# A change to a kernel

A Trainium2 kernel in raw Bass. Each change is traced through the code before it is run; then its result is given, and at the end why.

## The inputs

From the reference program:

~~~python
kernel_name = 'mk_flamingo_gated_d1_seqx_r4_ba1ed9'
~~~

The reference program's inputs, by name, type and shape:

~~~text
x: float32 [4, 512, 512]
fside_BxS2xS2_0: float32 [4, 512, 512]
ctx_1024: float32 [4, 512, 256]
g_xattn: float32 [1]
g_ffn: float32 [1]
L0_ffn_gate_w: float32 [16, 512]
L0_ffn_gate_b: float32 [16]
L0_ffn_w1_shared: float32 [512, 352]
L0_ffn_w2_shared: float32 [352, 512]
L0_ffn_w3_shared: float32 [512, 352]
L0_ffn_w1_routed: float32 [16, 512, 352]
L0_ffn_w2_routed: float32 [16, 352, 512]
L0_ffn_w3_routed: float32 [16, 512, 352]
~~~

## The kernel

This version passes the check below. Parts that the changes do not touch are left out, as marked.

~~~python
from contextlib import ExitStack
import concourse.bass as bass
from concourse import mybir
F32 = mybir.dt.float32
F32R = mybir.dt.float32r
BF16 = mybir.dt.bfloat16
I32 = mybir.dt.int32
U32 = mybir.dt.uint32
SIZE = {F32: 4, F32R: 4, BF16: 2, I32: 4, U32: 4}
ALU = mybir.AluOpType
ACT = mybir.ActivationFunctionType
AX = mybir.AxisListType
P = 128
TOPK = 4
QMAX = 127.0
Q_EPS = 1e-6
LN_EPS = 1e-5
ROUND = 1.5 * 2.0**23
ROWS = 4
def flamingo_moe(nc, x, w_gate_up, w_down, g_xattn, g_ffn, gate_w, gate_b, w1_shared, w2_shared,
                 w3_shared, w1_routed, w2_routed, w3_routed, out):
    B, S, D = x.shape
    I = w_down.shape[2]
    NE, _, H = w1_routed.shape
    TOK = B * S
    KC = D // P
    TT = TOK // P
    HSTEP = (H - P) // 2
    HC = [(0, HSTEP), (HSTEP, HSTEP), (2 * HSTEP, P)]
    assert S == ROWS * P and D == 4 * P and I == 2 * P and 2 * P < H < 3 * P and H % 2 == 0 and NE == 16
    TILES = (TOK * TOPK + NE * (P - 1)) // P
    CLEARS = 3 * (B - 1)
    CLEAR = (TILES + CLEARS - 1) // CLEARS
    REGION = P + TOK
    W13 = KC * 2 * H
    W2 = len(HC) * D
    ROW = D + NE
    LINEARS = {1: KC, 2: I // P}
    SCATTERS = ROWS * TOPK
    BE = ROWS * TOPK * NE
    x_rows = x.rearrange("b (r p) d -> b p r d", p=P)
    out_rows = out.rearrange("b (r p) d -> (b r) p d", p=P)
    dispatched = nc.dram_tensor("dispatched", [NE * REGION, ROW], F32, kind="Internal").ap()
    expert_out = nc.dram_tensor("expert_out", [CLEARS * CLEAR * P, D], F32, kind="Internal").ap()
    with ExitStack() as ctx:
        place = [(nc.sbuf_base + 31) // 32 * 32]
        def sb(name, shape, dt, at=None):
            n = SIZE[dt]
            for s in shape[1:]:
                n *= s
            where = place[0] if at is None else at
            if at is None:
                place[0] += (n + 31) // 32 * 32
            assert where + n <= nc.sbuf_usable_end, (name, where, n)
            return nc.alloc_sbuf_tensor_at(name, shape, dt, offset=where)
        def sem(name):
            return ctx.enter_context(nc.semaphore(name))
        bank = [ctx.enter_context(nc.psum_tensor(f"bank{i}", [P, 512], F32)) for i in range(8)]
# ... lines 59 to 83 left out
        onehot_all = sb("onehot_all", [P, TT * TOPK * NE], F32)
        row_all = sb("row_all", [P, TT * TOPK], F32)
# ... lines 86 to 158 left out
        shifted = sb("shifted", [P, TT * TOPK, NE], F32, at=shifted_at)
# ... lines 160 to 164 left out
        row_base = sb("row_base", [P, NE], F32)
        out_row_f = sb("out_row_f", [P, TT * TOPK], F32)
        out_row = sb("out_row", [P, TT * TOPK], U32)
# ... lines 168 to 205 left out
        def xn2_of(b):
            return xn2_last if b == B - 1 else xn2
        def acc_tile(t):
            return acc[:, bass.ds(t * D, D)]
        def ring13(half, slot_at, c, m):
            return half[:, bass.ds(slot_at + (c * 2 + m) * H, H)]
        def ring2(half, slot_at, c):
            return half[0:HC[c][1], bass.ds(slot_at + c * D, D)]
        STEPS = B + 3
        def parts(i):
            return i < B, 1 <= i <= B, 2 <= i <= B + 1, i >= 3
        block = ctx.enter_context(nc.Block())
        @block.sync
        def _(sp):
# ... lines 220 to 223 left out
            def load_batch(b):
                xb = x_rows[bass.ds(b, 1)].rearrange("a p r d -> (a p) r d")
                sp.dma_start(acc[:, bass.ds(b * ROWS * D, ROWS * D)].rearrange(
                    "p (r d) -> p r d", r=ROWS), xb).then_inc(s["x_loaded"], 16)
            def load_weights(b):
                src = w_gate_up[bass.ds(b, 1)].rearrange("a (r p) d -> p (a r) d", p=P)
                sp.dma_start(wa1[:, :, :], src).then_inc(s["wa1_loaded"], 16)
            def load_down(b):
                src = w_down[bass.ds(b, 1)].rearrange("a (r p) d -> p (a r) d", p=P)
                sp.dma_start(wa2[:, :, :], src).then_inc(s["wa2_loaded"], 16)
# ... lines 234 to 244 left out
            sp.dma_start(dispatched.rearrange("(e q) d -> q e d", e=NE)[0:P, :, :],
                         zero_rows[:, :].unsqueeze(1).to_broadcast([P, NE, ROW])).then_inc(
                             s["pads_written"], 16)
            sp.wait_ge(s["tables_ready"], 1)
# ... lines 249 to 251 left out
            def load_tile(t, k):
                row = sp.value_load(tab_row[0:1, bass.ds(t, 1)], min_val=0,
                                    max_val=NE * REGION - P)
                sp.dma_start(x_in[k][:, :], dispatched[bass.ds(row, P), :]).then_inc(tile_in[k], 16)
            def store_tile(t, k):
                sp.dma_start(expert_out[bass.ds(t * P, P), :], y_out[k][:, :]).then_inc(
                    y_stored[k], 16)
# ... lines 259 to 278 left out
            for k in range(2):
                sp.wait_ge(y_stored[k], 16 * ((TILES + 1 - k) // 2))
            sp.wait_ge(s["out_stored"], 16 * TT)
        @block.gpsimd
        def _(pool):
            g = nc.gpsimd
            own = [0]
            def done(ins):
                own[0] += 1
                ins.then_inc(s["pool_chain"], 1)
            def fence():
                pool.wait_ge(s["pool_chain"], own[0])
            def wait_alone():
                pool.nop(nofuse=True)
# ... lines 293 to 321 left out
            def load_hidden(m, w):
                pool.dma_start(raw13[:, :, m, :], w.rearrange("(c p) h -> p c h", p=P)).then_inc(
                    s[("raw1_in", "raw3_in")[m]], 16)
            def load_out(w2):
                pool.dma_start(raw2[0:HSTEP, 0:2, :], w2[0:2 * HSTEP, :].rearrange(
                    "(c p) n -> p c n", c=2)).then_inc(s["raw2_in"], 16)
                pool.dma_start(raw2[:, 2, :], w2[2 * HSTEP:H, :]).then_inc(s["raw2_in"], 16)
            def load_routed(e):
                def part(which):
                    w = {1: w1_routed, 3: w3_routed, 2: w2_routed}[which]
                    w = w[bass.ds(e, 1)].rearrange("a d h -> (a d) h")
                    load_out(w) if which == 2 else load_hidden(which // 2, w)
                return part
            def split_hidden(n, slot, m):
                hi, lo = (ring[:, slot * W13:(slot + 1) * W13].rearrange(
                    "p (c m h) -> p c m h", c=KC, m=2)[:, :, m, :] for ring in (ring13_hi, ring13_lo))
                pool.wait_ge(s[("hi1_in", "hi3_in")[m]], 16 * n + 16)
                g.tensor_tensor(lo, raw13[:, :, m, :], hi.bitcast(F32),
                                ALU.subtract).then_inc(s[("ready1", "ready3")[m]], 1)
            def fill(n, slot, free13, free2, load_next):
                raw_2 = raw2[:, :, :].rearrange("p c n -> p (c n)")
# ... lines 343 to 364 left out
                g.tensor_tensor(ring2_lo[:, at2:at2 + W2], raw_2,
                                ring2_hi[:, at2:at2 + W2].bitcast(F32),
                                ALU.subtract).then_inc(s["ready2"], 1)
                pool.wait_ge(s["ready2"], n + 1)
                wait_alone()
                load_next(2)
            def free():
                pass
# ... lines 373 to 375 left out
            def smoothed_weights(b, L):
                k = wide[L]
                pool.wait_ge(s[f"s_copied{L}"], b + 1)
                g.tensor_tensor(wa[L][:, :, :], wa[L][:, :, :],
                                s_row[L][:, :].unsqueeze(1).to_broadcast([P, ROWS, k]),
                                ALU.mult).then_inc(s[f"ws_ready{L}"], 1)
            def hidden_rows(b):
                pool.wait_ge(s["wsc_e1"], b + 1)
                pool.wait_ge(s["mm_e1"], ROWS * b + ROWS)
                for at, ready in ((0, "gate_half"), (I, "up_half")):
                    g.tensor_tensor(hid[:, :, at:at + I], hid[:, :, at:at + I],
                                    wscale1[:, at:at + I].unsqueeze(1).to_broadcast([P, ROWS, I]),
                                    ALU.mult).then_inc(s[ready], 1)
                pool.wait_ge(s["up_half"], b + 1)
                pool.wait_ge(s["silu_gate"], b + 1)
                g.tensor_tensor(xa2[:, :, :], hid[:, :, 0:I], hid[:, :, I:2 * I],
                                ALU.mult).then_inc(s["a_ready"], 1)
            def residual(b):
                for r in range(ROWS):
                    pool.wait_ge(s["mm_e2"], ROWS * b + r + 1)
                    t = b * ROWS + r
                    g.tensor_tensor(acc_tile(t), out2[r], acc_tile(t),
                                    ALU.add).then_inc(s["x1_done"], 1)
            def scatter(b, these):
                pool.wait_ge(s["rows_ready"], b + 1)
                for j in these:
                    g.indirect_dma_start(
                        out=dispatched, out_offset=bass.IndirectOffsetOnAxis(
                            ap=row_u[:, j:j + 1], axis=0),
                        in_=xn2_of(b)[:, j // TOPK, :], in_offset=None).then_inc(s["scattered"], 16)
# ... lines 406 to 424 left out
            pool.wait_ge(tile_in[0], 16)
            fill(2, 0, lambda: pool.wait_ge(s["sh_h"], TT), lambda: pool.wait_ge(s["sh_y"], TT),
                 load_routed(2))
            pool.wait_ge(s["tables_ready"], 1)
            def refill(n, slot, load_next):
                first = pool.value_load(tab_start[0:1, bass.ds(n - 2, 1)], min_val=0,
                                        max_val=TILES)
                fill(n, slot, lambda: pool.wait_ge(s["d_h"], first),
                     lambda: pool.wait_ge(s["d_y"], first), load_next)
# ... lines 434 to 437 left out
            def add_rows(k):
# ... lines 439 to 444 left out
                if k:
                    pool.wait_ge(s["gathered"], 16 * TT * k)
                for t in range(TT):
                    j = t * TOPK + k
                    g.indirect_dma_start(
                        out=acc_tile(t), out_offset=None, in_=expert_out,
                        in_offset=bass.IndirectOffsetOnAxis(ap=out_row[:, j:j + 1], axis=0),
                        compute_op=ALU.add).then_inc(
                            s["gathered"] if k < TOPK - 1 else last_gathered[t], 16)
                    if k == TOPK - 1 and t >= BEHIND:
                        store_out(t - BEHIND)
            BEHIND = 3
            def store_out(t):
                pool.wait_ge(last_gathered[t], 16)
                pool.dma_start(out_rows[t], acc_tile(t)).then_inc(s["out_stored"], 16)
            pool.wait_ge(s["out_rows_known"], 1)
            add_rows(0)
            refill(NE, 0, lambda which: None)
# ... lines 463 to 467 left out
        def _(pe):
# ... lines 469 to 475 left out
            def hidden(x_hi, x_lo, slot_at, into1, into3, chunks=range(KC)):
                outs = (into1[:, 0:H], into3[:, 0:H])
                for c in chunks:
                    for half, w, stop in ((x_hi, ring13_hi, False), (x_hi, ring13_lo, False),
                                          (x_lo, ring13_hi, True)):
                        for m in range(2):
                            last = mm(outs[m], half[:, c * P:(c + 1) * P],
                                      ring13(w, slot_at, c, m),
                                      start=(c == 0 and half is x_hi and w is ring13_hi),
                                      stop=(c == KC - 1 and stop))
                return last
            def hidden_t(act, into):
                for c, (at, size) in enumerate(HC):
                    last = transpose(into[0:size, c * P:(c + 1) * P], act[:, at:at + size],
                                     ident[:, :])
                return last
            def project(h_hi, h_lo, slot_at, into):
                n = 0
                for c, (_, size) in enumerate(HC):
                    for half, w in ((h_hi, ring2_hi), (h_hi, ring2_lo), (h_lo, ring2_hi)):
                        last = mm(into[:, :], half[0:size, c * P:(c + 1) * P],
                                  ring2(w, slot_at, c), start=(n == 0), stop=(n == 8))
                        n += 1
                return last
            def rows_t(tile, into, c, w):
                for r in range(ROWS):
                    last = transpose(into[:, r * P:(r + 1) * P], tile[:, r, c * P:(c + 1) * P],
                                     ident[:, :])
                return last
            def spread(into, column, chunks):
                for c in range(chunks):
                    last = transpose(into[:, c * P:(c + 1) * P],
                                     column[:, c:c + 1].to_broadcast([P, P]), ident[:, :])
                return last
            def c1(t, r):
                if r:
                    pe.wait_ge(s["sh_prod"], t)
                pe.wait_ge(s["xn2_lo"], t + 1)
                hidden(xt_hi[:, r, :], xt_lo[:, r, :], 0, bank[4], bank[5]).then_inc(s["sh_h"], 1)
            def c2(t, r):
                pe.wait_ge(s["sh_prod"], t + 1)
                if r:
                    pe.wait_ge(s["sh_lo"], t)
                hidden_t(h3[r % 2], bank[6]).then_inc(s["sh_t"], 1)
            def c3(t, r):
                pe.wait_ge(s["sh_lo"], t + 1)
                if r:
                    pe.wait_ge(s["sh_y_e"], t)
                project(ht_hi[r % 2], ht_lo[r % 2], 0, bank[7]).then_inc(s["sh_y"], 1)
            def w_columns(b, L):
                pe.wait_ge(s[f"wa{L}_loaded"], 16 * b + 16)
                if L == 1:
                    if b == 0:
                        pe.wait_ge(s["gate_lo_ready"], 1)
                    else:
                        pe.wait_ge(s["mm_e1"], ROWS * b)
                elif b:
                    pe.wait_ge(s["mm_e2"], ROWS * b)
                for c in range(LINEARS[L]):
# ... lines 535 to 537 left out
            def x_columns(b, L):
                if L == 1:
                    pe.wait_ge(s["xn_ready"], ROWS * b + ROWS)
                else:
                    pe.wait_ge(s["a_ready"], b + 1)
                chunks = LINEARS[L]
                for c in range(chunks):
                    if c < 2:
                        pe.wait_ge(s[f"w_max{L}"], chunks * (b + 1) - 1 + c)
                    else:
                        pe.wait_ge(s[f"x_max{L}"], chunks * b + c - 1)
                    rows_t(xa[L], bank[2 * (L - 1) + c % 2], c, 0).then_inc(s[f"x_t{L}"], 1)
            def smoothing(b, L):
                pe.wait_ge(s[f"smooth{L}"], b + 1)
                for j in (1, 0):
                    spread(bank[2 * (L - 1) + j], small[L]["smooth"][:, j, :],
                           LINEARS[L]).then_inc(s[f"bc{L}"], 1)
            def quantised_t(b, L):
                pairs = LINEARS[L] // 2
                n = 0
                for q, ready, t_done in ((wq[L], f"wq_ready{L}", f"wq_t{L}"),
                                         (xq[L], f"xq_ready{L}", f"xq_t{L}")):
                    pe.wait_ge(s[ready], b + 1)
                    for j in range(pairs):
                        into = bank[2 * (L - 1) + n % 2][:, :].bitcast(BF16)
                        if n >= 2:
                            pe.wait_ge(s[f"wq_e{L}"], 2 * b + j + 1)
                        for i in range(2):
                            for r in range(ROWS):
                                at = (2 * j + i) * P
                                last = transpose(into[:, (i * ROWS + r) * P:(i * ROWS + r + 1) * P],
                                                 q[:, r, at:at + P], ident_b[:, :])
                        last.then_inc(s[t_done], 1)
                        n += 1
            def quantised_mm(b, L):
                pairs = LINEARS[L] // 2
                even, odd = bank[2 * (L - 1)], bank[2 * (L - 1) + 1]
                pe.wait_ge(s[f"xq_e{L}" if pairs == 2 else f"wq_e{L}"], pairs * b + 1)
                spread(even, small[L]["q_scale"][:, 1, :], ROWS).then_inc(s[f"wsc{L}"], 1)
                for r in range(ROWS):
                    if r == 0:
                        pe.wait_ge(s[f"xq_e{L}"], pairs * b + pairs)
                        pe.wait_ge(s[f"wq_e{L}"], pairs * b + pairs)
                    elif r == 1:
                        pe.wait_ge(s[f"wsc_e{L}"], b + 1)
                    else:
                        pe.wait_ge(s[f"mm_e{L}"], ROWS * b + r - 1)
                    for c in range(LINEARS[L]):
                        last = mm((even if r % 2 else odd)[:, :], xq_t[L][:, c, r * P:(r + 1) * P],
                                  wq_t[L][:, c, :], start=(c == 0), stop=(c == LINEARS[L] - 1))
                    last.then_inc(s[f"mm{L}"], 1)
            def normed_t(b):
                if b:
                    pe.wait_ge(s["sh_prod"], ROWS * b)
                for r in range(ROWS):
                    pe.wait_ge(s["xn2_ready"], ROWS * b + r + 1)
                    if r >= 2:
                        pe.wait_ge(s["xn2_lo"], ROWS * b + r - 1)
                    for c in range(KC):
                        last = transpose(bank[4 + r % 2][:, c * P:(c + 1) * P],
                                         xn2_of(b)[:, r, c * P:(c + 1) * P], ident[:, :])
                    last.then_inc(s["xn2_t"], 1)
            def router(b):
                pe.wait_ge(s["xn2_lo"], ROWS * b + ROWS)
                n = 0
                for c in range(KC):
                    for xh, gh in ((xt_hi, gate_hi), (xt_lo, gate_hi), (xt_hi, gate_lo)):
                        last = mm(bank[4][0:NE, :], gh[:, c, :], xh[:, :, c * P:(c + 1) * P],
                                  start=(n == 0), stop=(n == 3 * KC - 1))
                        n += 1
                last.then_inc(s["logits_by_expert"], 1)
            def logits_by_token(b):
                pe.wait_ge(s["logits_copied"], b + 1)
                for r in range(ROWS):
                    last = transpose(beside[:, r * NE:(r + 1) * NE],
                                     logits_t[:, r * P:(r + 1) * P], ident[0:NE, 0:NE])
                last.then_inc(s["logits"], 1)
            def tokens_before(b):
                pe.wait_ge(s["taken_ready"], b + 1)
                for r in range(ROWS + 1):
                    into = beside[:, r * NE:(r + 1) * NE]
                    for q in range(min(r + 1, ROWS)):
                        last = mm(into, (before_b if q == r else ones_b)[:, :],
                                  taken[:, q * NE:(q + 1) * NE], start=(q == 0),
                                  stop=(q == min(r, ROWS - 1)))
                last.then_inc(s["prefix"], 1)
            for i in range(STEPS):
                first, second, shared, late = parts(i)
                b = i - 2
                t = b * ROWS
                if second:
                    w_columns(i - 1, 2)
                if first:
                    w_columns(i, 1)
                if late:
                    c3(t - 3, 1)
                    c1(t - 2, 2)
                if second:
                    x_columns(i - 1, 2)
                if late:
                    c1(t - 1, 3)
                if first:
                    x_columns(i, 1)
                if i == B + 1:
                    normed_t(b)
                if late:
                    c2(t - 2, 2)
                    c2(t - 1, 3)
                if shared and i <= B:
                    normed_t(b)
                if late:
                    c3(t - 2, 2)
                if shared:
                    router(b)
                if second:
                    smoothing(i - 1, 2)
                if first:
                    smoothing(i, 1)
                if late:
                    c3(t - 1, 3)
                if shared:
                    logits_by_token(b)
                    if b == 0:
                        pe.wait_ge(s["ready2"], 1)
                    c1(t, 0)
                if second:
                    quantised_t(i - 1, 2)
                if shared:
                    tokens_before(b)
                    c1(t + 1, 1)
                if second:
                    quantised_mm(i - 1, 2)
                if first:
                    quantised_t(i, 1)
                if shared:
                    pe.wait_ge(s["rows_ready"], b + 1)
                    c2(t, 0)
                    c2(t + 1, 1)
                if first:
                    quantised_mm(i, 1)
                if shared:
                    c3(t, 0)
            pe.wait_ge(s["tables_ready"], 1)
            hbank = [(bank[4], bank[5]), (bank[0], bank[1])]
            def load_t(t, k):
                pe.wait_ge(tile_in[k], 16 * (t // 2 + 1) if isinstance(t, int) else t * 8 + 16 - 8 * k)
                for c in range(KC):
                    last = transpose(bank[2 + k][:, c * P:(c + 1) * P],
                                     x_in[k][:, c * P:(c + 1) * P], ident[:, :])
                last.then_inc(s["xr_t"], 1)
            def tile_step(t, k):
                fixed = isinstance(t, int)
                slot_at = None
                if not fixed or t < TILES:
                    need = pe.value_load(tab_need[0:1, bass.ds(t, 1)], min_val=0,
                                         max_val=NE + 1)
                    slot_at = pe.value_load(tab_slot[0:1, bass.ds(t, 1)], min_val=0,
                                            max_val=1) * W13
                    pe.wait_ge(s["ready3"], need)
                    pe.wait_ge(s["xr_lo_s"], t + 1)
                    if not fixed or t >= 2:
                        pe.wait_ge(s["d_prod"], t - 1)
                    hidden(xr_hi[k], xr_lo[k], slot_at, *hbank[k], chunks=range(KC // 2))
                if not fixed or t >= 1:
                    pe.wait_ge(s["d_act"], t)
                    if not fixed or t >= 2:
                        pe.wait_ge(s["d_lo"], t - 1)
                    hidden_t(h3[1 - k], bank[6]).then_inc(s["d_t"], 1)
                if not fixed or t < TILES:
                    hidden(xr_hi[k], xr_lo[k], slot_at, *hbank[k],
                           chunks=range(KC // 2, KC)).then_inc(s["d_h"], 1)
                if not fixed or t + 1 < TILES:
                    load_t(t + 1, 1 - k)
                if not fixed or t >= 1:
                    slot = pe.value_load(tab_slot[0:1, bass.ds(t - 1, 1)], min_val=0, max_val=1)
                    need = pe.value_load(tab_need[0:1, bass.ds(t - 1, 1)], min_val=0,
                                         max_val=NE + 1)
                    pe.wait_ge(s["ready2"], need)
                    pe.wait_ge(s["d_lo"], t)
                    if not fixed or t >= 2:
                        pe.wait_ge(s["d_y_e"], t - 1)
                    project(ht_hi[1 - k], ht_lo[1 - k], slot * W2, bank[7]).then_inc(s["d_y"], 1)
# ... lines 720 to 728 left out
        def _(act):
            def copy(out, in_):
                return nc.scalar.activation(out, in_, ACT.Copy)
# ... lines 732 to 737 left out
            def norm(b, n):
                act.wait_ge(s[f"ln_var{n}"], b + 1)
                nc.scalar.activation(small[n]["std"][:, :], small[n]["mean_var"][:, :, 1],
                                     ACT.Sqrt, bias=eps_ln[:, :]).then_inc(s[f"ln_std{n}"], 1)
            def smooth_root(b, L):
                act.wait_ge(s[f"ratio{L}"], b + 1)
                nc.scalar.activation(small[L]["ratio"][:, :], small[L]["ratio"][:, :],
                                     ACT.Sqrt).then_inc(s[f"s_raw{L}"], 1)
            def copy_s(b, L):
                act.wait_ge(s[f"bc{L}"], 2 * b + 2)
                copy(s_row[L][:, :], bank[2 * (L - 1)][:, 0:wide[L]]).then_inc(
                    s[f"s_copied{L}"], 1)
            def over_scales(b, L):
                act.wait_ge(s[f"scales{L}"], b + 1)
                for w, t, ready in ((1, wa[L], f"wt{L}"), (0, xa[L], f"xs{L}")):
                    for r in range(ROWS):
                        last = nc.scalar.activation(t[:, r, :], t[:, r, :], ACT.Copy,
                                                    scale=small[L]["q_inv"][:, w, r:r + 1])
                    last.then_inc(s[ready], 1)
            def quantised_copies(b, L):
                pairs = LINEARS[L] // 2
                n = 0
                for dst, t_done, t_read in ((wq_t[L], f"wq_t{L}", f"wq_e{L}"),
                                            (xq_t[L], f"xq_t{L}", f"xq_e{L}")):
                    for j in range(pairs):
                        act.wait_ge(s[t_done], pairs * b + j + 1)
                        copy(dst[:, 2 * j:2 * j + 2, :].rearrange("p c t -> p (c t)"),
                             bank[2 * (L - 1) + n % 2][:, :].bitcast(BF16)).then_inc(s[t_read], 1)
                        n += 1
            def weight_scales(b, L):
                act.wait_ge(s[f"wsc{L}"], b + 1)
                if L == 1:
                    copy(wscale1[:, :], bank[0][:, :]).then_inc(s["wsc_e1"], 1)
                else:
                    nc.scalar.activation(wscale2[:, :], bank[2][:, :], ACT.Copy,
                                         scale=gates[:, 0:1]).then_inc(s["wsc_e2"], 1)
            def first_out(b):
                for r in range(ROWS):
                    act.wait_ge(s["mm1"], ROWS * b + r + 1)
                    nc.scalar.activation(hid[:, r, :], bank[1 - r % 2][:, :], ACT.Copy,
                                         scale=small[1]["q_scale"][:, 0, r:r + 1]).then_inc(
                                             s["mm_e1"], 1)
            def silu_gate(b):
                act.wait_ge(s["gate_half"], b + 1)
                nc.scalar.activation(hid[:, :, 0:I], hid[:, :, 0:I], ACT.Silu).then_inc(
                    s["silu_gate"], 1)
            def normed_halves(b):
                for r in range(ROWS):
                    act.wait_ge(s["xn2_t"], ROWS * b + r + 1)
                    copy(xt_hi[:, r, :], bank[4 + r % 2][:, :]).then_inc(s["xn2_hi"], 1)
            def copy_logits(b):
                act.wait_ge(s["logits_by_expert"], b + 1)
                copy(logits_t[:, :], bank[4][0:NE, :]).then_inc(s["logits_copied"], 1)
            def scores(b):
                act.wait_ge(s["logits"], b + 1)
                nc.scalar.activation(score[:, :], beside[:, 0:ROWS * NE], ACT.Exp,
                                     scale=-1.0).then_inc(s["exp_ready"], 1)
            def a1(t, r):
                act.wait_ge(s["sh_h"], t + 1)
                nc.scalar.activation(h1[r % 2][:, :], bank[4][:, 0:H], ACT.Silu).then_inc(
                    s["sh_h1"], 1)
            def a2(t, r):
                act.wait_ge(s["sh_t"], t + 1)
                copy(ht_hi[r % 2][:, :], bank[6][:, 0:len(HC) * P]).then_inc(s["sh_hi"], 1)
            expert_rows = expert_out.rearrange("(n t p) d -> n p t d", t=CLEAR, p=P)
            def clear_results(n):
                act.dma_start(expert_rows[bass.ds(n, 1)].rearrange("n p t d -> p (n t) d"),
                              zero_rows[:, 0:D].unsqueeze(1).to_broadcast([P, CLEAR, D])).then_inc(
                                  s["cleared"], 16)
            norm(0, 1)
# ... lines 808 to 856 left out
            def tile_step(t, k):
                fixed = isinstance(t, int)
                if not fixed or t >= 1:
                    act.wait_ge(s["d_t"], t)
                    copy(ht_hi[1 - k][:, :], bank[6][:, 0:len(HC) * P]).then_inc(s["d_hi"], 1)
                if not fixed or t < TILES:
                    act.wait_ge(s["d_h"], t + 1)
                    copy(h1[k][:, :], [bank[4], bank[0]][k][:, 0:H]).then_inc(s["d_h1"], 1)
                if not fixed or t + 1 < TILES:
                    act.wait_ge(s["xr_t"], t + 2)
                    copy(xr_hi[1 - k][:, :], bank[3 - k][:, :]).then_inc(s["xr_hi_s"], 1)
                if not fixed or t < TILES:
                    act.wait_ge(s["d_prod"], t + 1)
                    nc.scalar.activation(h3[k][:, :], h1[k][:, :], ACT.Silu).then_inc(
                        s["d_act"], 1)
# ... lines 872 to 882 left out
        def _(dve):
            v = nc.vector
            chain = {"n": 0}
            def step(ins):
                chain["n"] += 1
                ins.then_inc(s["dve_chain"], 1)
            def settle():
                dve.wait_ge(s["dve_chain"], chain["n"])
            def link(ins):
                step(ins)
                settle()
            dve.wait_ge(s["gate_hi_ready"], 1)
            v.tensor_tensor(gate_lo[:, :, :].rearrange("p c e -> p (c e)"), bank[0][:, 0:KC * NE],
                            gate_hi[:, :, :].rearrange("p c e -> p (c e)").bitcast(F32),
                            ALU.subtract).then_inc(s["gate_lo_ready"], 1)
            link(v.memset(bank[6][:, 0:3 * P], 0.0))
            def norm_stats(b, n):
                m = small[n]
                for r in range(ROWS):
                    last = v.bn_stats(m["stats"][:, r, :], acc_tile(b * ROWS + r))
                link(last)
                for r in range(ROWS):
                    last = v.bn_aggr(m["mean_var"][:, r, :], m["stats"][:, r, :])
                last.then_inc(s[f"ln_var{n}"], 1)
            def norm(b, n, dst, ready):
                m = small[n]
                dve.wait_ge(s[f"ln_std{n}"], b + 1)
                link(v.reciprocal(m["rstd"][:, :], m["std"][:, :]))
                for r in range(ROWS):
                    v.tensor_scalar(dst[:, r, 0:D], acc_tile(b * ROWS + r), m["mean_var"][:, r, 0:1],
                                    m["rstd"][:, r:r + 1], ALU.subtract, ALU.mult).then_inc(
                                        s[ready], 1)
            def column_max(b, which, L):
                for c in range(LINEARS[L]):
                    dve.wait_ge(s[f"{which}_t{L}"], LINEARS[L] * b + c + 1)
                    j = {"x": 0, "w": 1}[which]
                    v.tensor_reduce(small[L]["amax"][:, j, c:c + 1],
                                    bank[2 * (L - 1) + c % 2][:, :], AX.X, ALU.max,
                                    apply_absolute_value=True).then_inc(s[f"{which}_max{L}"], 1)
            def smoothing(b, L):
                m = small[L]
                dve.wait_ge(s[f"w_max{L}"], LINEARS[L] * (b + 1))
                dve.wait_ge(s[f"x_max{L}"], LINEARS[L] * (b + 1))
                link(v.tensor_scalar(m["amax"][:, :, :], m["amax"][:, :, :], Q_EPS, None, ALU.max))
                link(v.reciprocal(m["amax"][:, 1, :], m["amax"][:, 1, :]))
                v.tensor_tensor(m["ratio"][:, :], m["amax"][:, 0, :], m["amax"][:, 1, :],
                                ALU.mult).then_inc(s[f"ratio{L}"], 1)
            def smoothed(b, L):
                m = small[L]
                dve.wait_ge(s[f"s_raw{L}"], b + 1)
                link(v.tensor_scalar(m["smooth"][:, 0, :], m["ratio"][:, :], Q_EPS, None, ALU.max))
                v.reciprocal(m["smooth"][:, 1, :], m["smooth"][:, 0, :]).then_inc(
                    s[f"smooth{L}"], 1)
            def smooth_and_scale(b, L):
                k, m = wide[L], small[L]
                dve.wait_ge(s[f"bc{L}"], 2 * b + 1)
                link(v.tensor_tensor(xa[L][:, :, :], xa[L][:, :, :],
                                     bank[2 * L - 1][:, 0:k].unsqueeze(1).to_broadcast(
                                         [P, ROWS, k]), ALU.mult))
                step(v.tensor_reduce(m["row_max"][:, 0, :], xa[L][:, :, :], AX.X, ALU.max,
                                     apply_absolute_value=True))
                dve.wait_ge(s[f"ws_ready{L}"], b + 1)
                link(v.tensor_reduce(m["row_max"][:, 1, :], wa[L][:, :, :], AX.X, ALU.max,
                                     apply_absolute_value=True))
                link(v.tensor_scalar(m["q_scale"][:, :, :], m["row_max"][:, :, :], Q_EPS,
                                     1.0 / QMAX, ALU.max, ALU.mult))
                v.reciprocal(m["q_inv"][:, :, :], m["q_scale"][:, :, :]).then_inc(
                    s[f"scales{L}"], 1)
            def quantise(b, L, which):
                t, q, scaled, ready = {"w": (wa[L], wq[L], f"wt{L}", f"wq_ready{L}"),
                                       "x": (xa[L], xq[L], f"xs{L}", f"xq_ready{L}")}[which]
                dve.wait_ge(s[scaled], b + 1)
                link(v.tensor_scalar(t[:, :, :], t[:, :, :], -QMAX, ROUND, ALU.max, ALU.add))
                v.tensor_scalar(q[:, :, :], t[:, :, :], ROUND, QMAX, ALU.subtract,
                                ALU.min).then_inc(s[ready], 1)
            def second_out(b):
                dve.wait_ge(s["wsc_e2"], b + 1)
                for r in range(ROWS):
                    dve.wait_ge(s["mm2"], ROWS * b + r + 1)
                    if b and r == 0:
                        dve.wait_ge(s["x1_done"], ROWS * b)
                    v.scalar_tensor_tensor(out2[r], bank[3 - r % 2][:, :],
                                           small[2]["q_scale"][:, 0, r:r + 1], wscale2[:, :],
                                           ALU.mult, ALU.mult).then_inc(s["mm_e2"], 1)
            def normed(b):
                dve.wait_ge(s["x1_done"], ROWS * b + ROWS)
                if 0 < b < B - 1:
                    dve.wait_ge(s["scattered"], 16 * SCATTERS * b)
                norm_stats(b, 2)
                norm(b, 2, xn2_of(b), "xn2_ready")
            def low_halves(b):
                for r in range(ROWS):
                    dve.wait_ge(s["xn2_hi"], ROWS * b + r + 1)
                    v.tensor_tensor(xt_lo[:, r, :], bank[4 + r % 2][:, :],
                                    xt_hi[:, r, :].bitcast(F32), ALU.subtract).then_inc(
                                        s["xn2_lo"], 1)
            def sh_product(t, r):
                dve.wait_ge(s["sh_h1"], t + 1)
                v.tensor_tensor(h3[r % 2][:, :], h1[r % 2][:, :], bank[5][:, 0:H],
                                ALU.mult).then_inc(s["sh_prod"], 1)
            def sh_low(t, r):
                dve.wait_ge(s["sh_hi"], t + 1)
                v.tensor_tensor(ht_lo[r % 2][:, :], bank[6][:, 0:len(HC) * P],
                                ht_hi[r % 2][:, :].bitcast(F32), ALU.subtract).then_inc(
                                    s["sh_lo"], 1)
            def sh_add(t, r):
                dve.wait_ge(s["sh_y"], t + 1)
                v.scalar_tensor_tensor(acc_tile(t), bank[7][:, :], gates[:, 1:2], acc_tile(t),
                                       ALU.mult, ALU.add).then_inc(s["sh_y_e"], 1)
            def choose(b):
                dve.wait_ge(s["exp_ready"], b + 1)
                by_expert = score[:, :].rearrange("p (r e) -> p r e", r=ROWS)
                link(v.tensor_scalar(score[:, :], score[:, :], 1.0, None, ALU.add))
                link(v.reciprocal(score[:, :], score[:, :]))
                link(v.tensor_tensor(by_expert, by_expert,
                                     bias_e[:, :].unsqueeze(1).to_broadcast([P, ROWS, NE]),
                                     ALU.add))
                for r in range(ROWS):
                    step(v.max(top8[:, r, :], by_expert[:, r, :]))
                settle()
                for r in range(ROWS):
                    step(v.max_index(top8_at[:, r, :], top8[:, r, :], by_expert[:, r, :]))
                settle()
                link(v.tensor_copy(top_at[:, :].rearrange("p (r k) -> p r k", r=ROWS),
                                   top8_at[:, :, 0:TOPK]))
                link(v.tensor_tensor(
                    onehot[:, :].rearrange("p (j e) -> p j e", e=NE),
                    iota_e[:, :].unsqueeze(1).to_broadcast([P, ROWS * TOPK, NE]),
                    top_at[:, :].unsqueeze(2).to_broadcast([P, ROWS * TOPK, NE]),
                    ALU.is_equal))
                with nc.allow_low_precision("zeros and ones"):
                    v.tensor_reduce(
                        taken[:, :].rearrange("p (r e) -> p r e", r=ROWS),
                        onehot[:, :].rearrange("p (r k e) -> p r e k", r=ROWS, k=TOPK),
                        AX.X, ALU.add).then_inc(s["taken_ready"], 1)
                link(v.tensor_reduce(total4[:, :], top8[:, :, 0:TOPK], AX.X, ALU.add))
            def place_rows(b):
                by_expert = score[:, :].rearrange("p (r e) -> p r e", r=ROWS)
                by_taken = taken[:, :].rearrange("p (r e) -> p r e", r=ROWS)
                dve.wait_ge(s["taken_ready"], b + 1)
                link(v.reciprocal(total4[:, :], total4[:, :]))
                link(v.tensor_tensor(weight[:, :, :], by_expert,
                                     total4[:, :].unsqueeze(2).to_broadcast([P, ROWS, NE]),
                                     ALU.mult))
                link(v.tensor_tensor(weight[:, :, :], weight[:, :, :], by_taken, ALU.mult))
                step(v.tensor_scalar(xn2_of(b)[:, :, D:ROW], weight[:, :, :], gates[:, 1:2], None,
                                     ALU.mult))
                link(v.tensor_tensor_scan(rank[:, :], not_first[:, :, :].rearrange(
                    "p r e -> p (r e)"), taken[:, :], 0.0, ALU.mult, ALU.add))
                link(v.tensor_tensor(rank[:, :], rank[:, :], taken[:, :], ALU.mult))
                shape = [P, ROWS, TOPK, NE]
                link(v.tensor_tensor(
                    onehot[:, :].rearrange("p (r k e) -> p r k e", r=ROWS, k=TOPK),
                    rank[:, :].rearrange("p (r e) -> p r e", r=ROWS).unsqueeze(2).to_broadcast(
                        shape),
                    iota_k[:, :].unsqueeze(1).unsqueeze(3).to_broadcast(shape), ALU.is_equal))
                step(v.tensor_copy(onehot_all[:, bass.ds(b * BE, BE)], onehot[:, :]))
                dve.wait_ge(s["prefix"], b + 1)
                link(v.tensor_tensor(pos[:, :].rearrange("p (r e) -> p r e", r=ROWS),
                                     beside[:, 0:ROWS * NE].rearrange("p (r e) -> p r e", r=ROWS),
                                     next_row[:, :].unsqueeze(1).to_broadcast([P, ROWS, NE]),
                                     ALU.add))
                step(v.tensor_tensor(next_row[:, :], next_row[:, :],
                                     beside[:, ROWS * NE:(ROWS + 1) * NE], ALU.add))
                step(v.tensor_tensor(
                    picked[:, :].rearrange("p (r k e) -> p r k e", r=ROWS, k=TOPK),
                    onehot[:, :].rearrange("p (r k e) -> p r k e", r=ROWS, k=TOPK),
                    pos[:, :].rearrange("p (r e) -> p r e", r=ROWS).unsqueeze(2).to_broadcast(
                        shape), ALU.mult))
                settle()
                link(v.tensor_reduce(row_f[:, :],
                                     picked[:, :].rearrange("p (j e) -> p j e", e=NE),
                                     AX.X, ALU.add))
                if b:
                    dve.wait_ge(s["scattered"], 16 * SCATTERS * b)
                v.tensor_copy(row_u[:, :], row_f[:, :]).then_inc(s["rows_ready"], 1)
                link(v.tensor_copy(row_all[:, bass.ds(b * ROWS * TOPK, ROWS * TOPK)],
                                   row_f[:, :]))
            def tables():
                link(v.tensor_tensor(count[:, :], next_row[:, :], first_row[:, :], ALU.subtract))
                link(v.tensor_scalar(tiles_i[:, :], count[:, :], float(P - 1), None, ALU.add))
                link(v.tensor_scalar(tiles_i[:, :], tiles_i[:, :], 7, None,
                                     ALU.arith_shift_right))
                link(v.tensor_scalar(tiles_f[:, :], tiles_i[:, :], 1.0, None, ALU.max))
                link(v.tensor_tensor_scan(tile_end[:, :], one_e[:, :], tiles_f[:, :], 0.0, ALU.mult,
                                          ALU.add))
                link(v.tensor_tensor(tile_start[:, :], tile_end[:, :], tiles_f[:, :], ALU.subtract))
                link(v.tensor_copy(tab_start[:, :], tile_start[0:1, :]))
                link(v.tensor_scalar(tab_stored[:, 0, :], tile_end[0:1, :], 1.0, None, ALU.add))
                link(v.tensor_copy(tab_stored[:, 1, :], tile_end[0:1, :]))
                link(v.tensor_scalar(tab_stored[:, :, :], tab_stored[:, :, :], 1, 4,
                                     ALU.arith_shift_right, ALU.logical_shift_left))
                link(v.scalar_tensor_tensor(row_base[:, :], tile_end[:, :], -float(P),
                                            next_row[:, :], ALU.mult, ALU.add))
                row3 = [1, TILES, NE]
                link(v.tensor_tensor(begun[:, :, :], tile_start[0:1, :].unsqueeze(1).to_broadcast(row3),
                                     iota_t[:, :].unsqueeze(2).to_broadcast(row3), ALU.is_le))
                link(v.tensor_reduce(tile_expert[:, :], begun[:, :, :], AX.X, ALU.add))
            def more_tables():
                row3 = [1, TILES, NE]
                link(v.tensor_tensor(begun[:, :, :], begun[:, :, :],
                                     row_base[0:1, :].unsqueeze(1).to_broadcast(row3), ALU.mult))
                link(v.tensor_reduce(tile_base[:, :], begun[:, :, :], AX.X, ALU.max))
                link(v.tensor_scalar(tab_need[:, :], tile_expert[:, :], 1.0, None, ALU.add))
                link(v.tensor_scalar(tab_expert[:, :], tile_expert[:, :], 1.0, None, ALU.subtract))
                link(v.tensor_copy(tab_slot[:, :], tile_expert[:, :]))
                link(v.tensor_scalar(tab_slot[:, :], tab_slot[:, :], 1, None, ALU.bitwise_and))
                link(v.tensor_scalar(last_tile[:, :], next_row[0:1, NE - 1:NE], float(P), None,
                                     ALU.subtract))
                link(v.scalar_tensor_tensor(tile_base[:, :], iota_t[:, :], float(P),
                                            tile_base[:, :], ALU.mult, ALU.add))
                v.tensor_scalar(tab_row[:, :], tile_base[:, :], last_tile[:, :], None,
                                ALU.min).then_inc(s["tables_ready"], 1)
            dve.wait_ge(s["gates_ready"], 1)
            dve.wait_ge(s["consts"], 1)
            dve.wait_ge(s["x_loaded"], 16)
            norm_stats(0, 1)
            norm(0, 1, xa1, "xn_ready")
            for i in range(STEPS):
                first, second, shared, late = parts(i)
                b = i - 2
                t = b * ROWS
                linears = [2] * second + [1] * first
                if second:
                    column_max(i - 1, "w", 2)
                if late:
                    sh_add(t - 4, 0)
                if i == STEPS - 1:
                    tables()
                if first:
                    column_max(i, "w", 1)
                if shared:
                    normed(b)
                if late:
                    sh_add(t - 3, 1)
                    sh_product(t - 2, 2)
                if i == STEPS - 1:
                    more_tables()
                if second:
                    column_max(i - 1, "x", 2)
                if late:
                    sh_product(t - 1, 3)
                if first:
                    column_max(i, "x", 1)
                if i == B + 1:
                    low_halves(b)
                if late:
                    sh_low(t - 2, 2)
                    sh_low(t - 1, 3)
                if shared and i <= B:
                    low_halves(b)
                for L in linears:
                    smoothing(i + 1 - L, L)
                for L in linears:
                    smoothed(i + 1 - L, L)
                if late:
                    sh_add(t - 2, 2)
                if second:
                    smooth_and_scale(i - 1, 2)
                if first:
                    smooth_and_scale(i, 1)
                if late:
                    sh_add(t - 1, 3)
                if i == B + 1:
                    choose(b)
                if shared:
                    sh_product(t, 0)
                if second:
                    quantise(i - 1, 2, "w")
                    quantise(i - 1, 2, "x")
                if shared and i <= B:
                    choose(b)
                if first:
                    quantise(i, 1, "w")
                if shared:
                    place_rows(b)
                if first:
                    quantise(i, 1, "x")
                if second:
                    second_out(i - 1)
                if i + 1 < B:
                    dve.wait_ge(s["x_loaded"], 16 * (i + 2))
                    norm_stats(i + 1, 1)
                if shared:
                    sh_product(t + 1, 1)
                    sh_low(t, 0)
                    sh_low(t + 1, 1)
                if i + 1 < B:
                    norm(i + 1, 1, xa1, "xn_ready")
            link(v.tensor_tensor(
                shifted[:, :, :], onehot_all[:, :].rearrange("p (j e) -> p j e", e=NE),
                row_base[:, :].unsqueeze(1).to_broadcast([P, TT * TOPK, NE]), ALU.mult))
            link(v.tensor_reduce(out_row_f[:, :], shifted[:, :, :], AX.X, ALU.add))
            link(v.tensor_tensor(out_row_f[:, :], row_all[:, :], out_row_f[:, :], ALU.subtract))
            v.tensor_copy(out_row[:, :], out_row_f[:, :]).then_inc(s["out_rows_known"], 1)
            def wait_alone():
                dve.nop(nofuse=True)
            def low_rows(t, k):
                expert = dve.value_load(tab_expert[0:1, bass.ds(t, 1)], min_val=0, max_val=NE - 1)
                dve.wait_ge(s["xr_hi_s"], t + 1)
                v.tensor_tensor(xr_lo[k][:, :], bank[2 + k][:, :], xr_hi[k][:, :].bitcast(F32),
                                ALU.subtract).then_inc(s["xr_lo_s"], 1)
                v.tensor_copy(tile_weight[:, bass.ds(t, 1)],
                              x_in[k][:, bass.ds(expert + D, 1)]).then_inc(s["weight_picked"], 1)
            def tile_step(t, k):
                fixed = isinstance(t, int)
                if not fixed or t >= 1:
                    dve.wait_ge(s["d_hi"], t)
                    v.tensor_tensor(ht_lo[1 - k][:, :], bank[6][:, 0:len(HC) * P],
                                    ht_hi[1 - k][:, :].bitcast(F32), ALU.subtract).then_inc(
                                        s["d_lo"], 1)
                if not fixed or t < TILES:
                    dve.wait_ge(s["d_h1"], t + 1)
                    v.tensor_tensor(h1[k][:, :], h1[k][:, :], [bank[5], bank[1]][k][:, 0:H],
                                    ALU.mult).then_inc(s["d_prod"], 1)
                if not fixed or t + 1 < TILES:
                    low_rows(t + 1, 1 - k)
                if not fixed or t >= 1:
                    dve.wait_ge(s["d_y"], t)
                    if not fixed or t >= 3:
                        dve.wait_ge(y_stored[1 - k], (t + (k - 2)) * 8)
                    dve.wait_ge(s["weight_picked"], t)
                    wait_alone()
                    v.tensor_scalar(y_out[1 - k][:, :], bank[7][:, :],
                                    tile_weight[:, bass.ds(t - 1, 1)], None, ALU.mult).then_inc(
                                        s["d_y_e"], 1)
            low_rows(0, 0)
            for t in range(3):
                tile_step(t, t % 2)
            with dve.Fori(3, TILES - 2, 2) as t:
                tile_step(t, 1)
                tile_step(t + 1, 0)
            for t in range(3 + 2 * len(range(3, TILES - 2, 2)), TILES + 1):
                tile_step(t, t % 2)
_INS = ["x", "fside_BxS2xS2_0", "ctx_1024", "g_xattn", "g_ffn", "L0_ffn_gate_w", "L0_ffn_gate_b",
        "L0_ffn_w1_shared", "L0_ffn_w2_shared", "L0_ffn_w3_shared", "L0_ffn_w1_routed",
        "L0_ffn_w2_routed", "L0_ffn_w3_routed"]
_OUTS = [((4, 512, 512), "float32")]
def kernel(**inputs):
    import numpy as _np
    import concourse.bacc as _bacc
    from concourse import mybir as _mybir
    from concourse.bass_utils import run_bass_kernel_spmd as _run
    nc = _bacc.Bacc("TRN2", target_bir_lowering=False, num_devices=1)
    arrays, args = {}, []
    for name in _INS:
        a = _np.ascontiguousarray(inputs[name])
        arrays[f"in_{name}_dram"] = a
        args.append(nc.dram_tensor(f"in_{name}_dram", a.shape, _mybir.dt.from_np(a.dtype),
                                   kind="ExternalInput").ap())
    for i, (shape, dtype) in enumerate(_OUTS):
        args.append(nc.dram_tensor(f"out_{i}_dram", shape, _mybir.dt.from_np(_np.dtype(dtype)),
                                   kind="ExternalOutput").ap())
    flamingo_moe(nc, *args)
    r = _run(nc, [arrays], core_ids=[0])
    return r.results[0]["out_0_dram"]
~~~

## The check

Each version is built for the chip and then run in the instruction-level simulator with its race detector on. The run must end, and the outputs must be finite and agree with the reference within bounds. A version can fail by a data race, a semaphore race, a deadlock, NaN or inf, wrong values, a read of memory that it has not written, or a refusal by the build. The simulator fills memory that was never written with NaN and refuses most reads of bytes that still belong to an earlier tile. The race detector takes semaphore waits and drains, with what follows from them, as order. Queue order serves between TensorE's matmuls and transposes, except in the row-tile case below; on another engine it does not order a compute instruction's write after an earlier compute instruction's read, whatever the distance. It also counts as data races, when nothing orders them, two engines on one PSUM bank and 32-partition quadrant, reads included; two matmuls from different row tiles of one tiling mode into one bank and quadrant; and two Pool instructions in which different Q7 cores both read or both write the same 16 partitions, the cores being counted from each operand's start partition. A wait on an engine's compute instruction covers its earlier compute instructions. Most reads of SBUF or PSUM bytes last written under another tensor's name are refused, padding included.

## Change 1, to the kernel above

~~~diff
--- before.py
+++ after.py
@@ -607,6 +607,8 @@
                         n += 1
                 last.then_inc(s["logits_by_expert"], 1)
             def logits_by_token(b):
+                if b:
+                    pe.wait_ge(s["sh_lo"], ROWS * b)
                 pe.wait_ge(s["logits_copied"], b + 1)
                 for r in range(ROWS):
                     last = transpose(beside[:, r * NE:(r + 1) * NE],
@@ -653,7 +655,7 @@
                     smoothing(i - 1, 2)
                 if first:
                     smoothing(i, 1)
-                if late:
+                if late and i <= B:
                     c3(t - 1, 3)
                 if shared:
                     logits_by_token(b)
@@ -664,6 +666,9 @@
                     quantised_t(i - 1, 2)
                 if shared:
                     tokens_before(b)
+                if i == B + 1:
+                    c3(t - 1, 3)
+                if shared:
                     c1(t + 1, 1)
                 if second:
                     quantised_mm(i - 1, 2)
@@ -1135,16 +1140,18 @@
                     smoothing(i + 1 - L, L)
                 for L in linears:
                     smoothed(i + 1 - L, L)
+                if i == B + 1:
+                    choose(b)
                 if late:
                     sh_add(t - 2, 2)
                 if second:
                     smooth_and_scale(i - 1, 2)
                 if first:
                     smooth_and_scale(i, 1)
-                if late:
+                if i == B + 1:
+                    place_rows(b)
+                elif late:
                     sh_add(t - 1, 3)
-                if i == B + 1:
-                    choose(b)
                 if shared:
                     sh_product(t, 0)
                 if second:
@@ -1154,7 +1161,9 @@
                     choose(b)
                 if first:
                     quantise(i, 1, "w")
-                if shared:
+                if i == B + 1:
+                    sh_add(t - 1, 3)
+                elif shared:
                     place_rows(b)
                 if first:
                     quantise(i, 1, "x")
@@ -1169,12 +1178,6 @@
                     sh_low(t + 1, 1)
                 if i + 1 < B:
                     norm(i + 1, 1, xa1, "xn_ready")
-            link(v.tensor_tensor(
-                shifted[:, :, :], onehot_all[:, :].rearrange("p (j e) -> p j e", e=NE),
-                row_base[:, :].unsqueeze(1).to_broadcast([P, TT * TOPK, NE]), ALU.mult))
-            link(v.tensor_reduce(out_row_f[:, :], shifted[:, :, :], AX.X, ALU.add))
-            link(v.tensor_tensor(out_row_f[:, :], row_all[:, :], out_row_f[:, :], ALU.subtract))
-            v.tensor_copy(out_row[:, :], out_row_f[:, :]).then_inc(s["out_rows_known"], 1)
             def wait_alone():
                 dve.nop(nofuse=True)
             def low_rows(t, k):
@@ -1207,6 +1210,12 @@
                                     tile_weight[:, bass.ds(t - 1, 1)], None, ALU.mult).then_inc(
                                         s["d_y_e"], 1)
             low_rows(0, 0)
+            link(v.tensor_tensor(
+                shifted[:, :, :], onehot_all[:, :].rearrange("p (j e) -> p j e", e=NE),
+                row_base[:, :].unsqueeze(1).to_broadcast([P, TT * TOPK, NE]), ALU.mult))
+            link(v.tensor_reduce(out_row_f[:, :], shifted[:, :, :], AX.X, ALU.add))
+            link(v.tensor_tensor(out_row_f[:, :], row_all[:, :], out_row_f[:, :], ALU.subtract))
+            v.tensor_copy(out_row[:, :], out_row_f[:, :]).then_inc(s["out_rows_known"], 1)
             for t in range(3):
                 tile_step(t, t % 2)
             with dve.Fori(3, TILES - 2, 2) as t:
~~~

### Trace

1. The diff in order.
 - `logits_by_token`: for b > 0, PE gains a wait on `sh_lo` at ROWS*b.
 - PE at step i == B+1: `c3(t - 1, 3)` (bank 7, `ht_hi[1]`, `ht_lo[1]`, `sh_y`) leaves its place before `logits_by_token`.
 - The same call reappears after `tokens_before`, before `c1(t + 1, 1)`.
 - DVE at i == B+1: `choose(b)` moves ahead of `sh_add(t - 2, 2)`.
 - DVE at i == B+1: `place_rows(b)` takes the place of `sh_add(t - 1, 3)`, ahead of `sh_product(t, 0)`.
 - DVE at i == B+1: `sh_add(t - 1, 3)` takes the old place of `place_rows`, after `sh_product(t, 0)`.
 - The `shifted` / `out_row_f` / `out_row` block (`out_rows_known`) is removed from before `low_rows(0, 0)`.
 - It returns after `low_rows(0, 0)`, before `tile_step(0, 0)`.

2. Numbers. The output shape gives B=4 and S=512, so STEPS=7 and TT=16. At i=5, `first` and `second` are false and `shared` and `late` are true; b=3, t=12. At i=3 and i=4 both `late` and `i <= B` hold, so the old PE and DVE orders remain, apart from the added wait. At i=2, b=0 and there is no added wait. At i=6 only `late` holds, with t=16.

3. Added wait. Is it reachable, and what does it replace? At i=3 it asks `sh_lo` >= 4, and the `c3(3, 3)` just before has already waited `t + 1` = 4, so it is redundant. At i=4 it asks 8 in the same way. At i=5 it asks 12, the value which the departed `c3(11, 3)` used to ask. The twelfth increment is `sh_low(11, 3)`, which DVE issues before `choose(3)`. `sh_low(11)` waits `sh_hi` >= 12, from ACT's `a2`, which waits `sh_t` >= 12 from `c2(11, 3)`, already earlier on PE. The wait can be met.

4. Why it matters: the definition of `beside` is left out. Its users fit columns after 3*P of bank 6, but that is not printed. If it is bank 6, the logits transposes must follow ACT's and DVE's reads of bank 6 for token tile 11. `sh_lo` >= 12 gives DVE's read, and `sh_low` itself waits on `sh_hi`, which gives ACT's. The Trainium skill's PSUM page makes concurrent access by two engines to one bank and quadrant an error even at disjoint columns; the wait covers that.

5. PE and DVE at i=5 as a chain. PE: `c3(9,1)`, `c1(10,2)`, `c1(11,3)`, `normed_t(3)`, `c2(10,2)`, `c2(11,3)`, `c3(10,2)`, `router(3)`, `logits_by_token(3)`, `c1(12,0)`, `tokens_before(3)`, `c3(11,3)`, `c1(13,1)`, wait `rows_ready` 4, `c2(12,0)`, `c2(13,1)`, `c3(12,0)`. DVE: `sh_add(8,0)`, `normed`, `sh_add(9,1)`, products 10 and 11, `low_halves`, lows 10 and 11, `choose(3)`, `sh_add(10,2)`, `place_rows(3)`, `sh_product(12,0)`, `sh_add(11,3)`, `sh_product(13,1)`, lows 12 and 13.
 Does a cycle form?
 - `choose` needs `exp_ready` 4, from the logits; PE reaches them without `sh_add(10)`, because `c3(10,2)` asks `sh_y_e` >= 10, given by `sh_add(9,1)`.
 - `tokens_before` needs `taken_ready` 4 from `choose`.
 - `place_rows` needs `prefix` 4, which PE gives before `c3(11,3)`.
 - `c3(11,3)` needs `sh_y_e` >= 11 from `sh_add(10,2)`, ahead of `place_rows`.
 - `sh_product(12,0)` needs `sh_h1` 13, hence `c1(12,0)`, already issued.
 - `sh_add(11,3)` needs `sh_y` 12, from `c3(11,3)`.
 - `c1(13,1)` needs `sh_prod` 13, from `sh_product(12,0)`.
 Every arrow points backwards. No cycle in the printed lines.

6. ACT's order at i=5 is left out. `a1(13,1)` cannot precede `scores(3)`, since `c1(13,1)` followed `taken_ready` on PE before the change too. `a1(12,0)` may stand on either side, as `c1(12,0)` does not need the scores. None of ACT's printed helpers waits on `sh_y` or `sh_y_e`. That leaves no new arrow through ACT in what is printed.

7. `place_rows(3)` also waits `scattered` >= 16*16*3 = 768. Pool's batch loop (lines 406 to 424) is left out. `scatter(2)` itself depends only on `rows_ready` 3, from i=4; whether other Pool waits stand between cannot be seen.

8. Bank 7 without the old order. `c3(12, 0)` has r=0, so it omits the `sh_y_e` wait. Can it overwrite bank 7 under `sh_add(11,3)`? It waits `sh_lo` >= 13, from `sh_low(12,0)`, which DVE issues after `sh_add(11,3)`; a wait on an engine's compute instruction covers its earlier compute instructions. For `c3(11,3)` against `sh_add(10,2)`, `sh_y_e` >= 11 serves. Both hazards are held off.

9. The late `c3(11,3)` reads `ht_hi[1]` and `ht_lo[1]`. The next writers are `a2(13,1)`, waiting `sh_t` 14 from `c2(13,1)`, and `sh_low(13,1)` after `sh_hi` 14. `c2(13,1)` follows `c3(11,3)` on PE, and the Trainium skill's tensor page says matmuls complete in program order. Ordered.

10. `sh_product(12,0)` writes `h3[0]`, read by `c2(10,2)`. It needs `sh_h1` 13, through `sh_h` 13, whose increment rides on `c1(12,0)` after `c2(10,2)`. Bank 6 next: `tokens_before` writes `beside` after `taken_ready`, so after `scores` read it; `place_rows` reads it after `prefix`; `c2(12,0)` writes bank 6 after `rows_ready` 4, which covers those reads. All three are fenced.

11. DVE scratch at i=5. `place_rows` now closely follows `choose`. It starts with `taken_ready` 4, which covers the reads of `onehot` and `top_at`; `total4` was linked. Its overwrite of `onehot` comes after those. `sh_add(11,3)` touches only `acc_tile(11)`, `gates` and bank 7, none of which `place_rows` writes. `sh_add(12,0)` at i=6 remains later, so `sh_y_e` counts stay in tile order.

12. The moved output-row block. Its inputs `onehot_all`, `row_base` and `row_all` were linked or settled in `place_rows` and `tables`; `low_rows(0,0)` names none of them. The block still ends in `out_rows_known` before the DVE tile loop, so Pool's `out_rows_known` wait is met unconditionally. `link` counts stay right, since `low_rows` increments `xr_lo_s` and `weight_picked`, not `dve_chain`, and the block is outside the `Fori`.
 Does an earlier `low_rows(0,0)` depend on anything from the block? It needs `tables_ready` data (`tab_expert`, covered by the settled chain), `xr_hi_s` 1 and `x_in[0]`, all produced without `out_row`.

13. Storage. `shifted` is 64*16*4 = 4096 bytes at `shifted_at`, which is left out. Were it over `xr_lo[0]`, or over `h1`, now written by ACT while the block runs, the move would corrupt data. `x_in` and `xr_hi[0]` were already being filled beside the block before the change, so those overlaps are improbable. Nothing printed shows an overlap with `xr_lo`, `h1` or `tile_weight`.

14. Weighing. No operand is new and no space is added. The riskiest rearrangement is the logits transposes running without the earlier `c3(11,3)`, and the added `pe.wait_ge(s["sh_lo"], ROWS * b)` closes it; bank 7's reuse is closed by `sh_lo` 13. The residual doubts are the unseen address of `shifted` (B, F or G if it overlaps) and the unseen Pool order. The forecast is a pass.

Verdict before the run: it passes the check (chance of passing: 87 in 100).

### Result

The version deadlocked.

~~~text
DeadlockException: Deadlock detected!
simulate(): machine quiescent with 17 timeline(s) still parked — deadlock:
  core 0 I-244: parked on SemWait { wait: SyncWait { sync_type: semaphore, id: 212, ant_name: Some("s_weight_picked"), wait_mode: sem_ge_imm, wait_value: Some(1), wait_reg: None }, receive_overhead_ns: 0 }
  core 0 I-4465: parked on SemWait { wait: SyncWait { sync_type: semaphore, id: 203, ant_name: Some("s_d_h"), wait_mode: sem_ge_imm, wait_value: Some(1), wait_reg: None }, receive_overhead_ns: 8 }
  core 0 I-5417: parked on SemWait { wait: SyncWait { sync_type: semaphore, id: 195, ant_name: Some("s_sh_y"), wait_mode: sem_ge_imm, wait_value: Some(16), wait_reg: None }, receive_overhead_ns: 7 }
[cut]
~~~

## Trying a fix

I-5417 waits for `sh_y` >= 16: DVE's `sh_add(15, 3)` at i=6, where t=16. The sixteenth `sh_y` increment belongs to `c3(15, 3)`, which the change never issues. PE's old place now needs `late and i <= B`, true only at i=3 and 4; the new place needs i == B+1 = 5. STEPS is 7, so i=6 matches neither and `sh_y` stops at 15. DVE therefore never reaches `low_rows(0, 0)`, which gives `weight_picked` 1, the wait of I-244 (its line is likely left out). PE then lacks `xr_lo_s` 1, so ACT's `d_h` >= 1, I-4465, stays unmet. The repair must issue the call at i=6 while keeping the move at i=5. DVE's paired conditions use `elif` and lose no call.

~~~diff
--- before.py
+++ after.py
@@ -656,5 +656,5 @@
                 if first:
                     smoothing(i, 1)
-                if late and i <= B:
+                if late and i != B + 1:
                     c3(t - 1, 3)
                 if shared:
~~~

`c3` at r=3 now runs once at each i from 3 to 6, giving `sh_y` 16. At i=6 it waits `sh_lo` 16 and `sh_y_e` 15, both from DVE work ahead of `sh_add(15, 3)`, as in the passing kernel. DVE reached that call, so the i=5 order did not block it. The remaining risk is what the deadlock hid: the moved `shifted` block may overlap storage in use by the tile loop, since `shifted_at` is left out. A pass is likelier. Chance of passing: 82 in 100.

The patched version passed the check.

The pass confirms that restoring `c3(15, 3)` suffices; it was not run on a chip. The patch cures the fault, adds no wait and gives up nothing of the move at i=5. Widening the second guard to `i >= B + 1` would do as well. "I-5417 waits for `sh_y` >= 16: DVE's `sh_add(15, 3)`" is not settled: Pool's `fill(2, 0, ...)` also waits `sh_y` >= TT = 16. The line behind I-244 was a guess at left-out code.

## Why change 1 failed

A wait for at least a count can pass only if increments that sum to that count are issued in the run. Here `c3` is the one printed call that raises `sh_y`, once per token tile, and TT is 16. Before the change, the plain `if late:` issued the r=3 call at every trip where DVE's `late` asked for it, i=6 included. On a chip the wait would also be unsatisfiable and the kernel would hang; the Trainium skill's page on debugging hangs names unsatisfiable semaphore waits as a cause.

The trace in hindsight. Step 2 found the case and dropped it: "At i=6 only `late` holds, with t=16." It checked the new guard at i=3, 4 and 5 but never evaluated `late and i <= B` at 6, where 6 <= 4 is false. Step 5 then traced only i=5 and concluded "No cycle in the printed lines"; no cycle was needed, since an increment was missing. Step 11's remark that `sh_y_e` counts "stay in tile order" is true of DVE's issue order, but the trace did not count the producers of `sh_y` behind it. Step 12 said that Pool's `out_rows_known` wait is met unconditionally, yet its increment stands, as it did before the move, behind the DVE wait that never ends.

A table of `c3` calls by trip would have shown it: `STEPS = B + 3`, `parts` and both loops are printed in full. The doubts of step 14, over the address of `shifted` and the Pool order, were not the cause, and the patched version passed with all the moves in place.

To carry over. When a call in a pipelined loop is split between two guards, evaluate the guards at every trip where the old one held, the final drain trip included. Then count the increments against the largest wait.
